# A change to a kernel

A Trainium2 kernel in raw Bass. Each change is traced through the code before it is run; then its result is given, and at the end why.

## The kernel

This version passes the check below. Parts that the changes do not touch are left out, as marked.

~~~python
import concourse.bass as bass
from concourse import mybir
from contextlib import ExitStack
class Chain:
    def __init__(self, eng, sem):
        self.eng, self.sem, self.base, self.n = eng, sem, 0, 0
    def step(self, ins):
        ins.then_inc(self.sem, 1)
        self.n += 1
    def wait(self, apart=None):
        self.eng.wait_ge(self.sem, self.base + self.n)
        if apart is not None:
            self.eng.nop().then_inc(apart, 1)
    def link(self, ins, apart=None):
        self.step(ins)
        self.wait(apart)
    def enter(self, i, per):
        self.start, self.per = self.base + self.n, per
        self.base, self.n = self.start + i * per, 0
    def leave(self, turns):
        assert self.n == self.per, f"{self.n} steps a turn, not {self.per}"
        self.base, self.n = self.start + turns * self.per, 0
# ... lines 23 to 32 stand in the diff
    ds = bass.ds
    P = 128
    B, T, D = 8, 512, 128
    NT = B * T // P
    TQ = T // P
    NH, DK = 8, 16
    VOCAB = t["emb"].shape[0]
    EPS = 1e-5
    NE, HID, TOPK = 8, 384, 2
    HT = HID // P
    FT = t["f1"].shape[2] // P
    CAP = 1024
    SH = CAP // P
# ... lines 46 to 51 stand in the diff
    ctx = ExitStack()
    with ctx:
        space = ctx
        def sb(name, shape, dt=fp32):
            return space.enter_context(nc.sbuf_tensor(name, shape, dt))
# ... lines 57 to 62 stand in the diff
        ident = sb("ident", [P, P])
        ident_r = sb("ident_r", [P, P], f32r)
        ones_row = sb("ones_row", [1, 512])
        half_neg = sb("half_neg", [P, NT])
        token_id = sb("token_id", [P, NT], i32)
        tok_b = sb("tok_b", [P, D])
        stats = sb("stats", [P, NT, 6])
        mv = sb("mv", [P, NT, 2])
        var_eps = sb("var_eps", [P, NT])
        rstd = sb("rstd", [P, NT])
        rstd2 = sb("rstd2", [P, NT])
        y = sb("y", [P, TQ, D])
        yT = sb("yT", [P, T])
        gate_w = sb("gate_w", [P, NE])
        w1, w3 = sb("w1", [P, NE, HID]), sb("w3", [P, NE, HID])
# ... lines 78 to 91 stand in the diff
        wq, wk, wv = sb("wq", [P, D]), sb("wk", [P, D]), sb("wv", [P, NG * P])
        wo = sb("wo", [P, NG, D])
        bo_row = sb("bo_row", [1, D])
# ... lines 95 to 112 left out
        lent.close()
        space = ctx
        mix_w = sb("mix_w", [P, 5, D])
        wout = sb("wout", [P, D])
# ... lines 117 to 125 stand in the diff
        fb1 = sb("fb1", [P, NE * FT])
        fb2_row = sb("fb2_row", [1, NE * D])
        bits = sb("bits", [P, 30], i32)
        same_e, before = sb("same_e", [P, P]), sb("before", [P, P])
        lent = ExitStack()
        space = lent
        x_star = sb("x_star", [P, T])
        mixed = sb("mixed", [P, 4, T])
        k1 = sb("k1", [P, T])
# ... lines 135 to 141 left out
        both = sb("both", [P, 2, T])
# ... lines 143 to 148 left out
        space = ctx
# ... lines 150 to 178 left out
        out_rows = sb("out_rows", [P, 2, TQ, D])
        s_const = sem("s_const")
        s_weights0 = sem("s_weights0")
# ... lines 182 to 187 stand in the diff
        s_var, s_rstd = sem("s_var"), sem("s_rstd")
        s_y, s_yt, s_ytc = sem("s_y"), sem("s_yt"), sem("s_ytc")
# ... lines 190 to 194 left out
        s_ctx, s_sum, s_rec, s_bc, s_cn = sem("s_ctx"), sem("s_sum"), sem("s_rec"), sem("s_bc"), sem("s_cn")
        s_o = sem("s_o")
# ... lines 197 to 203 stand in the diff
        s_mu, s_w, s_sig, s_vsum = sem("s_mu"), sem("s_w"), sem("s_sig"), sem("s_vsum")
        s_vb, s_vbc, s_kv, s_kb = sem("s_vb"), sem("s_vbc"), sem("s_kv"), sem("s_kb")
# ... lines 206 to 232 left out
        WEIGHTS0 = [(gate_w[:, :], t["gate_w"]), (w1[:, :, :], t["w1"].rearrange("e d f -> d e f")),
                    (w3[:, :, :], t["w3"].rearrange("e d f -> d e f")),
                    (w2[:, :, :, :], t["w2"].rearrange("e (k p) d -> p e k d", p=P)),
# ... lines 236 to 241 stand in the diff
            eng.wait_ge(s_phase[n], 4)
        def maxima(p, hh):
# ... lines 244 to 246 left out
        block = ctx.enter_context(nc.Block())
        @block.sync
        def _(sp):
            for dst, src in CONSTS:
# ... lines 251 to 259 stand in the diff
                sp.wait_ge(s_phase[upto], 4)
                sp.dma_start(out.rearrange("b (j p) d -> p (b j) d", p=P), h[:, :, :]).then_inc(s_out, 16)
                sp.wait_ge(s_out, 16)
                return
            sp.wait_ge(s_phase[2], 4)
            for dst, src in WEIGHTS2:
                sp.dma_start(dst, src).then_inc(s_weights2, 16)
            sp.dma_start(out.rearrange("b (j p) d -> p (b j) d", p=P), h[:, :, :]).then_inc(s_out, 16)
            rows = y_rows.rearrange("(j p) d -> p j d", p=P)
            with sp.Fori(0, B) as b:
                sp.wait_ge(s_dy, b + 1)
                sp.dma_start(rows[:, ds(b * TQ, TQ), :], y[:, :, :]).then_inc(s_ystore, 16)
            sp.wait_ge(s_lprob, 1)
            sp.dma_start(prob[:, :], lg[:, :].rearrange("e (c n) -> e c n", c=NC)).then_inc(s_spread, 16)
            def load(i):
                for par in range(2):
                    wait(sp, s_fo, 4 * i + 2 * par - 2)
                    e = 2 * i + par
                    sp.dma_start(f1[:, par, :], t["f1"][ds(e, 1), :, :].rearrange("e d f -> d (e f)"))\
                      .then_inc(s_load[par], 16)
                    sp.dma_start(f2[:, par, :, :], t["f2"][ds(e, 1), :, :].rearrange("e (k p) d -> p (e k) d", p=P))\
                      .then_inc(s_load[par], 16)
            turns(sp, NE // 2, load)
            for half in range(2):
                sp.wait_ge(s_scatter[half], 16 * TQ * NB // 2)
            sp.wait_ge(s_out, 16)
        @block.gpsimd
# ... lines 287 to 292 stand in the diff
                pool.indirect_dma_start(
                    out=h[:, j, :], out_offset=None, in_=t["emb"],
                    in_offset=bass.IndirectOffsetOnAxis(ap=token_id[:, j:j + 1], axis=0),
                    bounds_check=VOCAB - 1, oob_is_err=False).then_inc(s_emb[j // TQ], 16)
            pool.wait_ge(s_var, 1)
            pool.tensor_tensor(rstd[:, :], var_eps[:, :], half_neg[:, :], ALU.pow).then_inc(s_rstd, 1)
            pool.wait_ge(s_var, 2)
            pool.tensor_tensor(rstd2[:, :], var_eps[:, :], half_neg[:, :], ALU.pow).then_inc(s_rstd, 1)
# ... lines 301 to 309 stand in the diff
            with pool.Fori(0, B) as b:
                pool.wait_ge(s_cvar, b + 1)
                pool.tensor_tensor(rstd[:, 0:TQ], var_eps[:, 0:TQ], half_neg[:, 0:TQ], ALU.pow).then_inc(s_crstd, 1)
                def add_directions(e):
# ... lines 314 to 316 left out
                    pool.tensor_tensor(both[:, e % 2, :], fwd[:, e % 2, 0:T], bwd[:, e % 2, 1:T + 1],
                                       ALU.add).then_inc(s_both, 1)
                for e in range(DK):
# ... lines 320 to 324 left out
                    pool.tensor_tensor(kv[:, e % 2, :], k1[:, :], v_all[:, e % 2, :], ALU.mult).then_inc(s_kv, 1)
# ... lines 326 to 338 left out
            def gather(i, m):
# ... lines 340 to 349 left out
                for q in range(TQ):
                    pool.indirect_dma_start(
                        out=picked[:, m % 2, q, :], out_offset=None, in_=y_rows,
                        in_offset=bass.IndirectOffsetOnAxis(ap=now_id[:, m, q:q + 1], axis=0),
                        bounds_check=B * T - 1, oob_is_err=False).then_inc(s_gather[m % 2], 16)
# ... lines 355 to 379 left out
        def _(act_e):
            act_e.wait_ge(*consts_in)
            ch = Chain(act_e, s_act)
            with act_e.Fori(0, B) as b:
# ... lines 384 to 386 left out
                for n in range(8):
# ... lines 388 to 392 left out
                    else:
                        nc.scalar.activation(q_rows[:, p, :], bank[:, n % 2, :], ACT.Copy).then_inc(s_repc, 1)
                for u in range(NU2):
# ... lines 396 to 403 left out
                    if u % 8 == 7:
                        act_e.wait_ge(s_av, 8 * b + 4 * g + 4)
                        nc.scalar.activation(ctx_raw[:, g, :], bank[:, 1, :], ACT.Copy).then_inc(s_ctx, 1)
            phase_end(act_e, 0)
# ... lines 408 to 425 stand in the diff
            act_e.wait_ge(s_weights1, 16 * len(WEIGHTS1))
            nc.scalar.activation(keep_mu[:, :], vec1[:, 0:4], ACT.Sigmoid).then_inc(s_mu, 1)
            with act_e.Fori(0, B) as b:
                act_e.wait_ge(s_cyt, b + 1)
                nc.scalar.activation(yT[:, :], bank[:, 0, :], ACT.Copy).then_inc(s_cytc, 1)
# ... lines 431 to 444 left out
                nc.scalar.activation(decay[:, :], decay[:, :], ACT.Exp, scale=-1.0).then_inc(s_w, 1)
# ... lines 446 to 449 left out
                for e in range(DK):
# ... lines 451 to 453 left out
                    nc.scalar.activation(v_all[:, e % 2, :], bank[:, 1 + e % 2, :], ACT.Copy).then_inc(s_vbc, 1)
# ... lines 455 to 457 left out
            with act_e.Fori(0, B) as b:
                act_e.wait_ge(s_dyt, b + 1)
                nc.scalar.activation(yT[:, :], bank[:, 0, :], ACT.Copy).then_inc(s_dytc, 1)
                act_e.wait_ge(s_dl, b + 1)
                act_e.nop().then_inc(s_apart_act, 1)
                nc.scalar.activation(lg[:, ds(b * T, T)], bank[0:NE, 1, :], ACT.Copy).then_inc(s_dlc, 1)
# ... lines 464 to 468 left out
            def experts(i):
                for m in range(4):
                    n, x = 4 * i + m, m // 2
                    act_e.wait_ge(s_xt, n + 1)
                    nc.scalar.activation(pickedT[:, m % 2, :], bank[:, m % 2, :], ACT.Copy).then_inc(s_xtc, 1)
# ... lines 474 to 480 stand in the diff
        @block.vector
        def _(dve):
# ... lines 483 to 485 left out
            v.tensor_copy(ident_r[:, :], ident[:, :]).then_inc(s_setup, 1)
            v.tensor_copy(spread[:, :, :], spread_f[:, :, :]).then_inc(s_setup, 1)
            v.memset(ones_row[:, :], 1.0).then_inc(s_setup, 1)
            v.memset(max_cols[:, :, :, :].bitcast(fp32), 0.0).then_inc(s_setup, 1)
            for b in range(B):
                dve.wait_ge(s_emb[b], 16 * TQ)
                hb = h[:, TQ * b:TQ * (b + 1), :]
# ... lines 493 to 495 left out
            ch.wait()
            for j in range(NT):
                ch.step(v.bn_aggr(mv[:, j, :], stats[:, j, :]))
            ch.wait()
# ... lines 500 to 508 left out
            with dve.Fori(0, B) as b:
# ... lines 510 to 554 left out
                def divide(g):
                    dve.wait_ge(s_sum, 2 * b + g + 1)
                    ch.link(v.reciprocal(recip[:, :], bank[:, 0, g * TQ * GH:(g + 1) * TQ * GH]))
                    v.tensor_copy(recip_cols[:, :, :].rearrange("p q (a c) -> p (q a) c", a=GH),
                                  recip[:, :, None].broadcast_to([P, TQ * GH, 32])).then_inc(s_rec, 1)
                    dve.wait_ge(s_bc, 2 * b + g + 1)
                    ch.step(v.tensor_tensor(ctx_n[:, g, :], ctx_raw[:, g, :], bank[:, 2, :], ALU.mult))
                    ch.wait()
                    dve.nop().then_inc(s_cn, 1)
# ... lines 564 to 573 left out
                hb = h[:, ds(b * TQ, TQ), :]
                ch.link(v.tensor_tensor(hb, hb, bank[:, 0, :].rearrange("p (q d) -> p q d", q=TQ), ALU.add))
            ch.leave(B)
# ... lines 577 to 646 stand in the diff
            dve.wait_ge(s_weights1, 16 * len(WEIGHTS1))
            dve.wait_ge(s_mu, 1)
            v.tensor_scalar(keep_mu[:, :], keep_mu[:, :], -1.0, 1.0, ALU.mult, ALU.add).then_inc(s_setup, 1)
            v.tensor_copy(pick[:, :, :].rearrange("p e n -> p (e n)"), pick_f).then_inc(s_setup, 1)
# ... lines 651 to 657 stand in the diff
                    last = v.bn_stats(stats[:, j, :], h[:, ds(b * TQ + j, 1), :].rearrange("p a d -> p (a d)"))
                ch.link(last, apart=s_apart)
                for j in range(TQ):
                    last = v.bn_aggr(mv[:, j, :], stats[:, j, :])
                ch.link(last)
                v.tensor_scalar(var_eps[:, 0:TQ], mv[:, 0:TQ, 1], EPS, None, ALU.add).then_inc(s_cvar, 1)
# ... lines 664 to 669 left out
                for m in (3, 1, 2, 0):
                    v.scalar_tensor_tensor(mixed[:, m, :], x_star[:, :], keep_mu[:, m:m + 1], yT[:, :],
                                           ALU.mult, ALU.add).then_inc(s_mix, 1)
                dve.wait_ge(s_proj, 5 * b + 2)
                v.tensor_copy(k1[:, :], bank[:, 2, :]).then_inc(s_kv_split, 1)
# ... lines 675 to 725 left out
                hb = h[:, ds(b * TQ, TQ), :]
# ... lines 727 to 736 left out
            def normalise(b):
# ... lines 738 to 744 left out
                v.tensor_scalar(var_eps[:, 0:TQ], mv[:, 0:TQ, 1], EPS, None, ALU.add).then_inc(s_dvar, 1)
                dve.wait_ge(s_drstd, b + 1)
                wait(dve, s_dyt, b)
                wait(dve, s_ystore, 16 * b)
# ... lines 749 to 755 left out
            ch.link(v.tensor_reduce(lg_top[:, :], lg[:, :], AX, ALU.max, negate=True))
            dve.nop().then_inc(s_ltop, 1)
            dve.wait_ge(s_lexp, 1)
            ch.link(v.reciprocal(lg_sum[:, :], lg_sum[:, :]))
# ... lines 760 to 766 stand in the diff
                v.tensor_scalar(hit[:, :], prob[:, :], cand[:, :].bitcast(fp32), None, ALU.is_ge, ALU.add,
                                accum_out=count[:, :]).then_inc(s_cnt, 1)
# ... lines 769 to 776 left out
            ch.wait()
            dve.nop().then_inc(s_cnt, 1)
# ... lines 779 to 805 left out
            wide = [P, 2 * P, SH]
# ... lines 807 to 843 left out
        def _(te):
            te.wait_ge(*consts_in)
            te.wait_ge(s_setup, 4)
            mm = te.matmul
            with te.Fori(0, B) as b:
# ... lines 849 to 944 left out
                for q in range(TQ):
# ... lines 946 to 948 left out
                    last = mm(o, ones_row[:, 0:P], bo_row[:, :], start=False, stop=True)
                last.then_inc(s_o, 1)
            phase_end(te, 0)
# ... lines 952 to 996 stand in the diff
                    last = te.transpose(bank[:, 0, q * P:(q + 1) * P], y[:, q, :], ident[:, :])
                last.then_inc(s_cyt, 1)
                for n, (m, bk) in enumerate(((3, 4), (1, 2), (2, 3), (0, 1))):
                    te.wait_ge(s_mix, 4 * b + n + 1)
                    mm(bank[:, bk, :], mix_w[:, m, :], mixed[:, m, :], start=True, stop=True).then_inc(s_proj, 1)
                mm(bank[:, 5, :], mix_w[:, 4, :], yT[:, :], start=True, stop=True).then_inc(s_proj, 1)
                te.wait_ge(s_kv_split, 3 * b + 3)
                mm(bank[:, 6, :], head_ones_r[:, :], part1[:, 2, :], start=True, stop=False)
                mm(bank[:, 6, :], head_ones_r[:, :], part1[:, 3, :], start=False, stop=True).then_inc(s_vsum, 1)
# ... lines 1006 to 1099 left out
            def down_block(i, m):
                n = 4 * i + m
                x, expert = (m // 2) % 2, 2 * i + (m // 2)
                te.wait_ge(s_gelu, FT * n + FT)
                wait(te, s_wy, n - 1)
# ... lines 1105 to 1111 stand in the diff
            down_block(NE // 2, -1)
            phase_end(te, 5)
def host_layout(x):
# ... lines 1115 to 1117 left out
    D, NH, DK, T = 128, 8, 16, 512
# ... lines 1119 to 1127 left out
    for p in range(4):
        for hh in range(2):
            for d in range(DK):
                src = (2 * p + hh) * DK + d
# ... lines 1132 to 1150 left out
    tri = np.tril(np.ones((8, 8), f), -1).reshape(1, 64)
    return {
# ... lines 1153 to 1164 left out
        "gate_w": c(x["L0_ffn_gate_w"].T),
        "w1": c(x["L0_ffn_w1"].transpose(0, 2, 1)), "w3": c(x["L0_ffn_w3"].transpose(0, 2, 1)),
# ... lines 1167 to 1172 stand in the diff
                            ("mu_r", "mu_k", "mu_v", "mu_w", "decay_A", "decay_B", "decay_base", "u",
                             "gn_w", "gn_b")], axis=1)),
        "pick": pick_e.reshape(128, 2048),
# ... lines 1176 to 1178 left out
        "bits": np.tile((1 << np.arange(29, -1, -1)).astype(np.int32), (128, 1)),
        "tile_no": c(np.tile((2 * np.arange(16)[None, None, :] + np.arange(2)[:, None, None]
                              + np.zeros((2, 8, 16))).reshape(1, 256).astype(f), (128, 1))),
        "count_up": np.tile(np.arange(128, dtype=f), (128, 1)),
# ... lines 1183 to 1199 left out
~~~

## The check

Each version is built for the chip and then run in the instruction-level simulator with its race detector on. The run must end, and the outputs must be finite and agree with the reference within bounds. A version can fail by a data race, a semaphore race, a deadlock, NaN or inf, wrong values, a read of memory that it has not written, or a refusal by the build. The simulator fills memory that was never written with NaN and refuses most reads of bytes that still belong to an earlier tile. The race detector takes semaphore waits and drains, with what follows from them, as order. Queue order serves between TensorE's matmuls and transposes, except in the row-tile case below; on another engine it does not order a compute instruction's write after an earlier compute instruction's read, whatever the distance. It also counts as data races, when nothing orders them, two engines on one PSUM bank and 32-partition quadrant, reads included; two matmuls from different row tiles of one tiling mode into one bank and quadrant; and two Pool instructions in which different Q7 cores both read or both write the same 16 partitions, the cores being counted from each operand's start partition. A wait on an engine's compute instruction covers its earlier compute instructions. Most reads of SBUF or PSUM bytes last written under another tensor's name are refused, padding included.

## Change 1, to the kernel above

~~~diff
--- before.py
+++ after.py
@@ -23,10 +23,12 @@
 def wait(eng, sem, value):
     if not (isinstance(value, int) and value <= 0):
         eng.wait_ge(sem, value)
-def turns(eng, n, body):
+def turns(eng, n, body, last=False):
     body(0)
-    with eng.Fori(1, n) as i:
+    with eng.Fori(1, n - last) as i:
         body(i)
+    if last:
+        body(n - 1)
 def lm_tower(nc, t, out, upto=3):
     fp32, f32r, i32 = mybir.dt.float32, mybir.dt.float32r, mybir.dt.int32
     ALU, ACT, AX = mybir.AluOpType, mybir.ActivationFunctionType, mybir.AxisListType.X
@@ -46,6 +48,9 @@
     NB = NE * CAP // T
     bf16 = mybir.dt.bfloat16
     SHT = t["sw1"].shape[1] // P
+    XT = (TOPK * B * T // P + NE) // (2 * TQ) * (2 * TQ)
+    assert XT >= TOPK * B * T // P + NE - 1
+    XG = XT // TQ
     SCALE = DK ** -0.5
     GH = 4
     NG = NH // GH
@@ -57,6 +62,8 @@
         def sem(name):
             return ctx.enter_context(nc.semaphore(name))
         y_rows = nc.dram_tensor("y_rows", (B * T, D), fp32, kind="Internal").ap()
+        x_slots = nc.dram_tensor("x_slots", (XT * P, D), fp32, kind="Internal").ap()
+        e_slots = nc.dram_tensor("e_slots", (XT * P, D), fp32, kind="Internal").ap()
         out_flat = out.rearrange("b t d -> (b t) d")
         bank = ctx.enter_context(nc.psum_tensor("bank", [P, 8, 512], fp32))
         h = sb("h", [P, NT, D])
@@ -78,14 +85,8 @@
         w2 = sb("w2", [P, NE, HT, D])
         sw1, sw3, sw2 = sb("sw1", [P, SHT * P]), sb("sw3", [P, SHT * P]), sb("sw2", [P, SHT, D])
         tri = sb("tri", [P, NE, NE])
-        top = sb("top", [P, TQ])
-        score = sb("score", [P, TQ, NE])
-        better = sb("better", [P, TQ, NE, NE])
-        tied = sb("tied", [P, TQ, NE, NE])
-        comb = sb("comb", [P, TQ, NE])
         gated = sb("gated", [P, 2, T])
-        act = sb("act", [P, 2, SHT, T])
-        acc = sb("acc", [P, TQ, D])
+        act = sb("act", [P, SHT + 2, T])
         lent = ExitStack()
         space = lent
         vec = sb("vec", [P, 8])
@@ -117,9 +118,37 @@
         vec1 = sb("vec1", [P, 10])
         keep_mu = sb("keep_mu", [P, 4])
         pick = sb("pick", [P, DK, P], f32r)
-        pick_f = act[:, 0, 0:4, :].rearrange("p k n -> p (k n)")
+        pick_f = act[:, 0:4, :].rearrange("p k n -> p (k n)")
         head_ones = sb("head_ones", [P, P])
         head_ones_r = sb("head_ones_r", [P, P], f32r)
+        lent = ExitStack()
+        space = lent
+        y_all, yT_all = sb("y_all", [P, NT, D]), sb("yT_all", [P, B * T])
+        logit, score = sb("logit", [P, NT, NE]), sb("score", [P, NT, NE])
+        top = sb("top", [P, NT])
+        better, tied = sb("better", [P, NT, NE, NE]), sb("tied", [P, NT, NE, NE])
+        rank_e = sb("rank_e", [P, NT, NE])
+        sel = sb("sel", [P, TOPK, NT, NE])
+        chosen_e = sb("chosen_e", [P, NE, NT])
+        strict, all_ones = sb("strict", [P, P]), sb("all_ones", [P, P])
+        goes_on = sb("goes_on", [P, NE, NT])
+        total, upto_tile = sb("total", [P, NE, NT]), sb("upto_tile", [P, NE, NT])
+        place_e = sb("place_e", [P, NE, NT])
+        taken = sb("taken", [P, NE])
+        taken_i = sb("taken_i", [P, NE], i32)
+        tiles_of, tile_end, row_base = sb("tiles_of", [P, NE]), sb("tile_end", [P, NE]), sb("row_base", [P, NE])
+        picked_e = sb("picked_e", [P, TOPK, NT, NE])
+        row_f, row_id = sb("row_f", [P, TOPK, NT]), sb("row_id", [P, TOPK, NT], i32)
+        weight = sb("weight", [P, TOPK, NT])
+        tile_up = sb("tile_up", [1, XT])
+        past = sb("past", [1, XT, NE])
+        owner_f, owner = sb("owner_f", [1, XT]), sb("owner", [1, XT], i32)
+        x_rows = sb("x_rows", [P, 2, TQ, D])
+        turned = sb("turned", [P, 4, HT + 1, P])
+        e_rows = sb("e_rows", [P, 2, TQ, D])
+        back = sb("back", [P, 2, TQ, TOPK, D])
+        lent.close()
+        space = ctx
         router = sb("router", [P, NE])
         f1 = sb("f1", [P, 2, FT * P])
         f2 = sb("f2", [P, 2, FT, D])
@@ -182,6 +211,7 @@
         s_setup = sem("s_setup")
         s_emb = [sem(f"s_emb{b}") for b in range(B)]
         s_apart, s_apart_act, s_apart_pool = sem("s_apart"), sem("s_apart_act"), sem("s_apart_pool")
+        s_apart_te = sem("s_apart_te")
         s_dve, s_act, s_pool = sem("s_dve"), sem("s_act"), sem("s_pool")
         s_out = sem("s_out")
         s_phase = [sem(f"s_phase{n}") for n in range(6)]
@@ -197,7 +227,16 @@
         s_bvar, s_brstd = sem("s_bvar"), sem("s_brstd")
         s_by, s_byt, s_bytc = sem("s_by"), sem("s_byt"), sem("s_bytc")
         s_logit, s_logc, s_escore = sem("s_logit"), sem("s_logc"), sem("s_escore")
+        s_zeroed, s_cleared, s_routing = sem("s_zeroed"), sem("s_cleared"), sem("s_routing")
+        s_before, s_total, s_rows, s_owner = sem("s_before"), sem("s_total"), sem("s_rows"), sem("s_owner")
+        s_dispatch = sem("s_dispatch")
         s_gu, s_silu, s_actv, s_ye, s_yec = sem("s_gu"), sem("s_silu"), sem("s_actv"), sem("s_ye"), sem("s_yec")
+        s_xload = [sem("s_xload0"), sem("s_xload1")]
+        s_estore = [sem("s_estore0"), sem("s_estore1")]
+        s_eup, s_esilu, s_eact, s_tr, s_trc = sem("s_eup"), sem("s_esilu"), sem("s_eact"), sem("s_tr"), sem("s_trc")
+        s_edown, s_erows = sem("s_edown"), sem("s_erows")
+        s_back = [sem("s_back0"), sem("s_back1")]
+        s_added = sem("s_added")
         s_cvar, s_crstd = sem("s_cvar"), sem("s_crstd")
         s_cy, s_cyt, s_cytc, s_star = sem("s_cy"), sem("s_cyt"), sem("s_cytc"), sem("s_star")
         s_mix, s_proj, s_kv_split = sem("s_mix"), sem("s_proj"), sem("s_kv_split")
@@ -236,6 +275,8 @@
                     (sw1[:, :], t["sw1"]), (sw3[:, :], t["sw3"]),
                     (sw2[:, :, :], t["sw2"].rearrange("(k p) d -> p k d", p=P)),
                     (tri[:, :, :], t["tri"].partition_broadcast(P))]
+        ROUTING = [(strict[:, :], t["strict"]), (tile_up[:, :], t["tile_up"])]
+        zero_rows = act[:, 0:3, :].rearrange("p k n -> p (k n)")[:, 0:XT * D // 8]
         consts_in = (s_const, 16 * len(CONSTS))
         def phase_end(eng, n):
             eng.nop().then_inc(s_phase[n], 1)
@@ -251,9 +292,33 @@
                 sp.dma_start(dst, src).then_inc(s_const, 16)
             for dst, src in WEIGHTS0:
                 sp.dma_start(dst, src).then_inc(s_weights0, 16)
+            sp.wait_ge(s_zeroed, 1)
+            sp.dma_start(x_slots.rearrange("(p n r) d -> p n (r d)", p=P, n=8),
+                         zero_rows[:, None, :].broadcast_to([P, 8, XT * D // 8])).then_inc(s_cleared, 16)
             sp.wait_ge(s_phase[0], 4)
+            for dst, src in ROUTING:
+                sp.dma_start(dst, src).then_inc(s_routing, 16)
             for dst, src in WEIGHTS1[1:]:
                 sp.dma_start(dst, src).then_inc(s_weights1, 16)
+            sp.wait_ge(s_dispatch, 16 * TOPK * NT)
+            def load_rows(i, par):
+                g = 2 * i + par
+                wait(sp, s_tr, TQ * (g - 1))
+                sp.dma_start(x_rows[:, par, :, :], x_in[:, ds(g * TQ, TQ), :]).then_inc(s_xload[par], 16)
+            def store_rows(g, par):
+                sp.wait_ge(s_erows, g + 1)
+                sp.dma_start(e_out[:, ds(g * TQ, TQ), :], e_rows[:, par, :, :]).then_inc(s_estore[par], 16)
+            x_in, e_out = (a.rearrange("(t p) d -> p t d", p=P) for a in (x_slots, e_slots))
+            def tiles(i):
+                for par in range(2):
+                    load_rows(i, par)
+                    if not isinstance(i, int) or i:
+                        store_rows(2 * i + par - 2, par)
+            turns(sp, XG // 2, tiles)
+            for par in range(2):
+                store_rows(XG - 2 + par, par)
+            for par in range(2):
+                sp.wait_ge(s_estore[par], 16 * (XG // 2 + par))
             sp.wait_ge(s_phase[1], 4)
             sp.dma_start(*WEIGHTS1[0]).then_inc(s_weights1, 16)
             if upto < 3:
@@ -287,6 +352,7 @@
         def _(pool):
             pool.memset(h[:, :, :], 0.0).then_inc(s_pool, 1)
             pool.memset(half_neg[:, :], -0.5).then_inc(s_pool, 1)
+            pool.memset(zero_rows, 0.0).then_inc(s_zeroed, 1)
             pool.wait_ge(s_pool, 2)
             pool.wait_ge(*consts_in)
             for j in range(NT):
@@ -301,9 +367,30 @@
             phase_end(pool, 0)
             if upto < 1:
                 return
-            with pool.Fori(0, B) as b:
-                pool.wait_ge(s_bvar, b + 1)
-                pool.tensor_tensor(rstd[:, 0:TQ], var_eps[:, 0:TQ], half_neg[:, 0:TQ], ALU.pow).then_inc(s_brstd, 1)
+            pool.memset(all_ones[:, :], 1.0).then_inc(s_setup, 1)
+            pool.memset(goes_on[:, :, :], 1.0).then_inc(s_pool, 1)
+            pool.wait_ge(s_pool, 3)
+            pool.memset(goes_on[:, :, 0:1], 0.0).then_inc(s_setup, 1)
+            pool.wait_ge(s_bvar, 1)
+            pool.tensor_tensor(rstd[:, :], var_eps[:, :], half_neg[:, :], ALU.pow).then_inc(s_brstd, 1)
+            pool.wait_ge(s_rows, 1)
+            pool.wait_ge(s_cleared, 16)
+            for j in range(NT):
+                for k in range(TOPK):
+                    pool.indirect_dma_start(
+                        out=x_slots, out_offset=bass.IndirectOffsetOnAxis(ap=row_id[:, k, j:j + 1], axis=0),
+                        in_=y_all[:, j, :], in_offset=None, bounds_check=XT * P - 1).then_inc(s_dispatch, 16)
+            for par in range(2):
+                pool.wait_ge(s_estore[par], 16 * (XG // 2 + par))
+            for b in range(B):
+                if b >= 2:
+                    pool.wait_ge(s_added, b - 1)
+                for q in range(TQ):
+                    for k in range(TOPK):
+                        pool.indirect_dma_start(
+                            out=back[:, b % 2, q, k, :], out_offset=None, in_=e_slots,
+                            in_offset=bass.IndirectOffsetOnAxis(ap=row_id[:, k, b * TQ + q:b * TQ + q + 1], axis=0),
+                            bounds_check=XT * P - 1, oob_is_err=False).then_inc(s_back[b % 2], 16)
             phase_end(pool, 1)
             if upto < 2:
                 return
@@ -408,18 +495,42 @@
             if upto < 1:
                 return
             act_e.wait_ge(s_weights0, 16 * len(WEIGHTS0))
-            NX = 3 * NE + SHT
-            with act_e.Fori(0, B) as b:
+            for b in range(B):
                 act_e.wait_ge(s_byt, b + 1)
-                nc.scalar.activation(yT[:, :], bank[:, 0, :], ACT.Copy).then_inc(s_bytc, 1)
-                act_e.wait_ge(s_logc, b + 1)
-                nc.scalar.activation(score[:, :, :], score[:, :, :], ACT.Exp).then_inc(s_escore, 1)
-                for n in range(NX):
-                    act_e.wait_ge(s_gu, NX * b + n + 1)
-                    if n >= 2:
-                        act_e.wait_ge(s_actv, NX * b + n - 1)
-                    nc.scalar.activation(gated[:, n % 2, :], bank[:, 2 + 2 * (n % 2), :],
-                                         ACT.Silu).then_inc(s_silu, 1)
+                nc.scalar.activation(yT_all[:, b * T:(b + 1) * T], bank[:, 2 + b % 2, :], ACT.Copy).then_inc(s_bytc, 1)
+            act_e.wait_ge(s_logc, 1)
+            nc.scalar.activation(score[:, :, :], score[:, :, :], ACT.Exp).then_inc(s_escore, 1)
+            def shared(b0, b1):
+                with act_e.Fori(b0, b1) as b:
+                    for n in range(SHT):
+                        act_e.wait_ge(s_gu, SHT * b + n + 1)
+                        if n >= 2:
+                            act_e.wait_ge(s_actv, SHT * b + n - 1)
+                        nc.scalar.activation(gated[:, n % 2, :], bank[:, 2 + 2 * (n % 2), :],
+                                             ACT.Silu).then_inc(s_silu, 1)
+            def tiles(i):
+                for m in range(8):
+                    n = 8 * i + m
+                    act_e.wait_ge(s_eup, n + 1)
+                    wait(act_e, s_eact, n - 1)
+                    nc.scalar.activation(gated[:, m % 2, 0:HID], bank[:, 2 + 2 * (m % 2), 0:HID],
+                                         ACT.Silu).then_inc(s_esilu, 1)
+                    copy_turned(n, m)
+            def copy_turned(n, m):
+                act_e.wait_ge(s_tr, n + 3)
+                first = isinstance(n, int) and n < 1
+                last = isinstance(n, int) and n + 2 >= XT
+                k0, k1 = (HT if first else 0), (HT if last else HT + 1)
+                nc.scalar.activation(turned[:, m % 4, k0:k1, :].rearrange("p k n -> p (k n)"),
+                                     bank[:, 6 + m % 2, k0 * P:k1 * P], ACT.Copy).then_inc(s_trc, 1)
+            shared(0, B // 2)
+            act_e.wait_ge(s_actv, SHT * B // 2)
+            copy_turned(-2, -2)
+            copy_turned(-1, -1)
+            turns(act_e, XT // 8, tiles, last=True)
+            copy_turned(XT, XT)
+            act_e.wait_ge(s_eact, XT)
+            shared(B // 2, B)
             phase_end(act_e, 1)
             if upto < 2:
                 return
@@ -474,7 +585,7 @@
                     for k in range(FT):
                         act_e.wait_ge(s_up, FT * n + k + 1)
                         act_e.nop().then_inc(s_apart_act, 1)
-                        nc.scalar.activation(act[:, m % 2, k, :], bank[:, 2 + k, :], ACT.Gelu,
+                        nc.scalar.activation(act[:, FT * (m % 2) + k, :], bank[:, 2 + k, :], ACT.Gelu,
                                              bias=fb1[:, ds(i * 2 * FT + x * FT + k, 1)]).then_inc(s_gelu, 1)
             turns(act_e, NE // 2, experts)
             phase_end(act_e, 5)
@@ -577,70 +688,142 @@
             phase_end(dve, 0)
             if upto < 1:
                 return
-            NX = 3 * NE + SHT
             dve.wait_ge(s_weights0, 16 * len(WEIGHTS0))
+            dve.wait_ge(s_routing, 16 * len(ROUTING))
+            def row(a, j):
+                return a[:, ds(j, 1), :].rearrange("p a d -> p (a d)")
             with dve.Fori(0, B) as b:
-                ch.enter(b, 2 + 10 + NE + 1)
-                for j in range(TQ):
-                    last = v.bn_stats(stats[:, j, :], h[:, ds(b * TQ + j, 1), :].rearrange("p a d -> p (a d)"))
-                ch.link(last, apart=s_apart)
-                for j in range(TQ):
-                    last = v.bn_aggr(mv[:, j, :], stats[:, j, :])
-                ch.link(last)
-                v.tensor_scalar(var_eps[:, 0:TQ], mv[:, 0:TQ, 1], EPS, None, ALU.add).then_inc(s_bvar, 1)
-                dve.wait_ge(s_brstd, b + 1)
-                for j in range(TQ):
-                    last = v.tensor_scalar(y[:, j, :], h[:, ds(b * TQ + j, 1), :].rearrange("p a d -> p (a d)"),
-                                           mv[:, j, 0:1], rstd[:, j:j + 1], ALU.subtract, ALU.mult)
+                ch.enter(b, 1)
+                for q in range(TQ):
+                    last = v.bn_stats(row(stats, b * TQ + q), row(h, b * TQ + q))
+                ch.step(last)
+            ch.leave(B)
+            ch.wait()
+            for j in range(NT):
+                last = v.bn_aggr(mv[:, j, :], stats[:, j, :])
+            ch.link(last)
+            v.tensor_scalar(var_eps[:, :], mv[:, :, 1], EPS, None, ALU.add).then_inc(s_bvar, 1)
+            dve.wait_ge(s_brstd, 1)
+            with dve.Fori(0, B) as b:
+                for q in range(TQ):
+                    last = v.tensor_scalar(row(y_all, b * TQ + q), row(h, b * TQ + q),
+                                           mv[:, ds(b * TQ + q, 1), 0], rstd[:, ds(b * TQ + q, 1)],
+                                           ALU.subtract, ALU.mult)
                 last.then_inc(s_by, 1)
-                dve.wait_ge(s_logit, b + 1)
-                logit = bank[:, 1, 0:TQ * NE].rearrange("p (q e) -> p q e", e=NE)
-                ch.link(v.tensor_reduce(top[:, :], logit, AX, ALU.max))
-                v.tensor_tensor(score[:, :, :], logit, top[:, :, None].broadcast_to([P, TQ, NE]),
-                                ALU.subtract).then_inc(s_logc, 1)
-                dve.wait_ge(s_escore, b + 1)
-                ch.link(v.tensor_reduce(top[:, :], score[:, :, :], AX, ALU.add))
-                ch.link(v.reciprocal(top[:, :], top[:, :]))
-                ch.link(v.tensor_tensor(score[:, :, :], score[:, :, :],
-                                        top[:, :, None].broadcast_to([P, TQ, NE]), ALU.mult))
-                for q in range(TQ):
-                    other = score[:, q, None, :].broadcast_to([P, NE, NE])
-                    own = score[:, q, :, None].broadcast_to([P, NE, NE])
-                    v.tensor_tensor(better[:, q, :, :], other, own, ALU.is_gt)
-                    last = v.tensor_tensor(tied[:, q, :, :], other, own, ALU.is_equal)
-                ch.link(last)
-                for q in range(TQ):
-                    last = v.tensor_tensor(tied[:, q, :, :], tied[:, q, :, :], tri[:, :, :], ALU.mult)
-                ch.link(last)
-                ch.link(v.tensor_tensor(better[:, :, :, :].rearrange("p q e f -> p (q e f)"),
-                                        better[:, :, :, :].rearrange("p q e f -> p (q e f)"),
-                                        tied[:, :, :, :].rearrange("p q e f -> p (q e f)"), ALU.add))
-                ch.link(v.tensor_reduce(comb[:, :, :], better[:, :, :, :], AX, ALU.add))
-                ch.link(v.tensor_scalar(comb[:, :, :], comb[:, :, :], float(TOPK), None, ALU.is_lt))
-                ch.link(v.tensor_tensor(comb[:, :, :], comb[:, :, :], score[:, :, :], ALU.mult))
-                n = 0
-                for x in range(NE + 1):
-                    for k in range(HT if x < NE else SHT):
-                        dve.wait_ge(s_silu, NX * b + n + 1)
-                        if k == 0 and x >= 2:
-                            dve.wait_ge(s_ye, (NE + 1) * b + x - 1)
-                        v.tensor_tensor(act[:, x % 2, k, :], gated[:, n % 2, :], bank[:, 3 + 2 * (n % 2), :],
-                                        ALU.mult).then_inc(s_actv, 1)
-                        n += 1
-                    dve.wait_ge(s_ye, (NE + 1) * b + x + 1)
-                    ye = bank[:, 6 + x % 2, :].rearrange("p (q d) -> p q d", q=TQ)
-                    if x == NE:
-                        ch.step(v.tensor_tensor(h[:, ds(b * TQ, TQ), :], ye, acc[:, :, :], ALU.add))
-                        ch.wait()
-                        dve.nop().then_inc(s_yec, 1)
-                        continue
-                    for q in range(TQ):
-                        onto = acc[:, q, :] if x else h[:, ds(b * TQ + q, 1), :].rearrange("p a d -> p (a d)")
-                        last = v.scalar_tensor_tensor(acc[:, q, :], ye[:, q, :], comb[:, q, x:x + 1], onto,
-                                                      ALU.mult, ALU.add)
-                    ch.link(last)
-                    dve.nop().then_inc(s_yec, 1)
-            ch.leave(B)
+            wide = [P, NT, NE]
+            dve.wait_ge(s_logit, 1)
+            ch.link(v.tensor_copy(logit[:, :, :], bank[:, 1, 0:NT * NE].rearrange("p (j e) -> p j e", e=NE)))
+            ch.link(v.tensor_reduce(top[:, :], logit[:, :, :], AX, ALU.max))
+            v.tensor_tensor(score[:, :, :], logit[:, :, :], top[:, :, None].broadcast_to(wide),
+                            ALU.subtract).then_inc(s_logc, 1)
+            dve.wait_ge(s_escore, 1)
+            ch.link(v.tensor_reduce(top[:, :], score[:, :, :], AX, ALU.add))
+            ch.link(v.reciprocal(top[:, :], top[:, :]))
+            ch.link(v.tensor_tensor(score[:, :, :], score[:, :, :], top[:, :, None].broadcast_to(wide), ALU.mult))
+            pairs = [P, NT, NE, NE]
+            other, own = score[:, :, None, :].broadcast_to(pairs), score[:, :, :, None].broadcast_to(pairs)
+            v.tensor_tensor(better[:, :, :, :], other, own, ALU.is_gt)
+            ch.link(v.tensor_tensor(tied[:, :, :, :], other, own, ALU.is_equal))
+            ch.link(v.tensor_tensor(tied[:, :, :, :], tied[:, :, :, :], tri[:, None, :, :].broadcast_to(pairs),
+                                    ALU.mult))
+            ch.link(v.tensor_tensor(better[:, :, :, :].rearrange("p q e f -> p (q e f)"),
+                                    better[:, :, :, :].rearrange("p q e f -> p (q e f)"),
+                                    tied[:, :, :, :].rearrange("p q e f -> p (q e f)"), ALU.add))
+            ch.link(v.tensor_reduce(rank_e[:, :, :], better[:, :, :, :], AX, ALU.add))
+            v.tensor_scalar(chosen_e[:, :, :].rearrange("p e j -> p j e"), rank_e[:, :, :], float(TOPK), None,
+                            ALU.is_lt).then_inc(s_before, 1)
+            for k in range(TOPK):
+                last = v.tensor_scalar(sel[:, k, :, :], rank_e[:, :, :], float(k), None, ALU.is_equal)
+            ch.link(last)
+            dve.wait_ge(s_total, 1)
+            dve.wait_ge(s_setup, 6)
+            flat = "p e j -> p (e j)"
+            ch.link(v.tensor_copy(total[:, :, :].rearrange(flat), bank[:, 3, 0:NE * NT]))
+            ch.link(v.tensor_reduce(taken[:, :], total[:, :, :], AX, ALU.add))
+            ch.link(v.tensor_scalar(taken[:, :], taken[:, :], float(P - 1), None, ALU.add))
+            ch.link(v.tensor_copy(taken_i[:, :], taken[:, :]))
+            ch.link(v.tensor_scalar(taken_i[:, :], taken_i[:, :], 7, None, ALU.arith_shift_right))
+            ch.link(v.tensor_copy(tiles_of[:, :], taken_i[:, :]))
+            ch.link(v.tensor_tensor_scan(tile_end[:, :], all_ones[:, 0:NE], tiles_of[:, :], 0.0, ALU.mult, ALU.add))
+            v.tensor_tensor(row_base[:, :], tile_end[:, :], tiles_of[:, :], ALU.subtract)
+            ch.link(v.tensor_tensor(past[:, :, :], tile_up[:, :, None].broadcast_to([1, XT, NE]),
+                                    tile_end[0:1, None, :].broadcast_to([1, XT, NE]), ALU.is_ge))
+            ch.link(v.tensor_reduce(owner_f[:, :], past[:, :, :], AX, ALU.add))
+            ch.link(v.tensor_scalar(owner_f[:, :], owner_f[:, :], float(NE - 1), None, ALU.min))
+            v.tensor_copy(owner[:, :], owner_f[:, :]).then_inc(s_owner, 1)
+            ch.link(v.tensor_tensor_scan(upto_tile[:, :, :].rearrange(flat), goes_on[:, :, :].rearrange(flat),
+                                         total[:, :, :].rearrange(flat), 0.0, ALU.mult, ALU.add))
+            ch.link(v.tensor_tensor(upto_tile[:, :, :], upto_tile[:, :, :], total[:, :, :], ALU.subtract))
+            ch.link(v.tensor_tensor(place_e[:, :, :].rearrange(flat), upto_tile[:, :, :].rearrange(flat),
+                                    bank[:, 2, 0:NE * NT], ALU.add))
+            ch.link(v.scalar_tensor_tensor(place_e[:, :, :], row_base[:, :, None].broadcast_to([P, NE, NT]),
+                                           float(P), place_e[:, :, :], ALU.mult, ALU.add))
+            for k in range(TOPK):
+                last = v.tensor_tensor(picked_e[:, k, :, :], sel[:, k, :, :],
+                                       place_e[:, :, :].rearrange("p e j -> p j e"), ALU.mult)
+            ch.link(last)
+            for k in range(TOPK):
+                last = v.tensor_reduce(row_f[:, k, :], picked_e[:, k, :, :], AX, ALU.add)
+            ch.link(last)
+            v.tensor_copy(row_id[:, :, :], row_f[:, :, :]).then_inc(s_rows, 1)
+            for k in range(TOPK):
+                last = v.tensor_tensor(picked_e[:, k, :, :], sel[:, k, :, :], score[:, :, :], ALU.mult)
+            ch.link(last)
+            for k in range(TOPK):
+                last = v.tensor_reduce(weight[:, k, :], picked_e[:, k, :, :], AX, ALU.add)
+            ch.link(last)
+            def shared(b):
+                for n in range(SHT):
+                    dve.wait_ge(s_silu, SHT * b + n + 1)
+                    v.tensor_tensor(act[:, n, :], gated[:, n % 2, :], bank[:, 3 + 2 * (n % 2), :],
+                                    ALU.mult).then_inc(s_actv, 1)
+                dve.wait_ge(s_ye, b + 1)
+                hb = h[:, ds(b * TQ, TQ), :].rearrange("p q d -> p (q d)")
+                dve.nop().then_inc(s_apart, 1)
+                ch.step(v.tensor_tensor(hb, bank[:, 6, :], hb, ALU.add))
+                ch.wait()
+                dve.nop().then_inc(s_yec, 1)
+            def tiles(i):
+                for m in range(8):
+                    n = 8 * i + m
+                    if m == 2 and not (isinstance(i, int) and i == 0):
+                        rows_out(i, -1)
+                    if m == 6:
+                        rows_out(i, 0)
+                    dve.wait_ge(s_esilu, n + 1)
+                    dve.wait_ge(s_tr, n + 2)
+                    v.tensor_tensor(act[:, SHT + m % 2, 0:HID], gated[:, m % 2, 0:HID],
+                                    bank[:, 3 + 2 * (m % 2), 0:HID], ALU.mult).then_inc(s_eact, 1)
+            def rows_out(i, k):
+                par = k % 2
+                dve.wait_ge(s_edown, TQ * (2 * i + k + 1))
+                wait(dve, s_estore[par], 16 * i)
+                v.tensor_copy(e_rows[:, par, :, :].rearrange("p q d -> p (q d)"), bank[:, par, :]).then_inc(s_erows, 1)
+            dve.nop().then_inc(s_estore[1], 16)
+            dve.wait_ge(s_cleared, 16)
+            ch.enter(0, 1)
+            start1 = ch.start
+            with dve.Fori(0, B // 2) as b:
+                ch.base, ch.n = start1 + b, 0
+                shared(b)
+            turns(dve, XT // 8, tiles)
+            rows_out(XT // 8, -1)
+            base1 = start1 + B // 2
+            with dve.Fori(0, B // 2) as i:
+                ch.base, ch.n = base1 + 5 * i, 0
+                shared(B // 2 + i)
+                for par in range(2):
+                    b = 2 * i + par
+                    dve.wait_ge(s_back[par], 16 * TQ * TOPK * (i + 1))
+                    dve.nop().then_inc(s_apart, 1)
+                    for k in range(TOPK):
+                        for q in range(TQ):
+                            last = v.scalar_tensor_tensor(row(h, b * TQ + q), back[:, par, q, k, :],
+                                                          weight[:, k, ds(b * TQ + q, 1)], row(h, b * TQ + q),
+                                                          ALU.mult, ALU.add)
+                        ch.link(last, apart=s_apart)
+                    dve.nop().then_inc(s_added, 1)
+            ch.base, ch.n = base1 + 5 * (B // 2), 0
             phase_end(dve, 1)
             if upto < 2:
                 return
@@ -651,7 +834,7 @@
             v.tensor_copy(head_ones_r[:, :], head_ones[:, :]).then_inc(s_setup, 1)
             v.memset(fwd[:, :, 0:1], 0.0).then_inc(s_setup, 1)
             v.memset(bwd[:, :, T:T + 1], 0.0).then_inc(s_setup, 1)
-            dve.wait_ge(s_setup, 9)
+            dve.wait_ge(s_setup, 11)
             with dve.Fori(0, B) as b:
                 ch.enter(b, 2 + 3 + 3 + 7 + 1)
                 for j in range(TQ):
@@ -760,7 +943,7 @@
             v.tensor_scalar(lg[:, :], lg[:, :], lg_sum[:, :], None, ALU.mult).then_inc(s_lprob, 1)
             dve.wait_ge(s_spread, 16)
             dve.wait_ge(s_weights2, 16 * len(WEIGHTS2))
-            dve.wait_ge(s_setup, 11)
+            dve.wait_ge(s_setup, 13)
             with dve.Fori(0, 30) as i:
                 ch.enter(i, 3)
                 ch.link(v.tensor_tensor(cand[:, :], thr[:, :], bits[:, ds(i, 1)], ALU.bitwise_or))
@@ -952,45 +1135,104 @@
             if upto < 1:
                 return
             te.wait_ge(s_weights0, 16 * len(WEIGHTS0))
-            NX = 3 * NE + SHT
-            with te.Fori(0, B) as b:
+            te.wait_ge(s_routing, 16 * len(ROUTING))
+            for b in range(B):
                 te.wait_ge(s_by, b + 1)
+                if b >= 2:
+                    te.wait_ge(s_bytc, b - 1)
                 for q in range(TQ):
-                    last = te.transpose(bank[:, 0, q * P:(q + 1) * P], y[:, q, :], ident[:, :])
+                    last = te.transpose(bank[:, 2 + b % 2, q * P:(q + 1) * P], y_all[:, b * TQ + q, :], ident[:, :])
                 last.then_inc(s_byt, 1)
-                te.wait_ge(s_bytc, b + 1)
+            te.wait_ge(s_bytc, B)
+            for j in range(NT):
+                last = mm(bank[:, 1, j * NE:(j + 1) * NE], yT_all[:, j * P:(j + 1) * P], gate_w[:, :],
+                          start=True, stop=True)
+            last.then_inc(s_logit, 1)
+            te.wait_ge(s_before, 1)
+            te.wait_ge(s_setup, 6)
+            taken_all = chosen_e[:, :, :].rearrange("p e j -> p (e j)")
+            mm(bank[:, 2, 0:NE * NT], strict[:, :], taken_all, start=True, stop=True)
+            mm(bank[:, 3, 0:NE * NT], all_ones[:, :], taken_all, start=True, stop=True).then_inc(s_total, 1)
+            def shared(b):
+                for k in range(SHT):
+                    c = slice(k * P, (k + 1) * P)
+                    if k >= 2:
+                        te.wait_ge(s_actv, SHT * b + k - 1)
+                    g = 2 + 2 * (k % 2)
+                    yT_b = yT_all[:, ds(b * T, T)]
+                    mm(bank[:, g, :], sw1[:, c], yT_b, start=True, stop=True)
+                    mm(bank[:, g + 1, :], sw3[:, c], yT_b, start=True, stop=True).then_inc(s_gu, 1)
+                te.wait_ge(s_actv, SHT * b + SHT)
                 for q in range(TQ):
-                    last = mm(bank[:, 1, q * NE:(q + 1) * NE], yT[:, q * P:(q + 1) * P], gate_w[:, :],
-                              start=True, stop=True)
-                last.then_inc(s_logit, 1)
-                def down(x):
-                    K = HT if x < NE else SHT
-                    te.wait_ge(s_actv, NX * b + HT * x + K)
-                    if x >= 2:
-                        te.wait_ge(s_yec, (NE + 1) * b + x - 1)
-                    for q in range(TQ):
-                        for k in range(K):
-                            w = w2[:, x, k, :] if x < NE else sw2[:, k, :]
-                            last = mm(bank[:, 6 + x % 2, q * P:(q + 1) * P], act[:, x % 2, k, q * P:(q + 1) * P],
-                                      w, start=(k == 0), stop=(k == K - 1))
-                    last.then_inc(s_ye, 1)
-                n = 0
-                for x in range(NE + 1):
-                    for k in range(HT if x < NE else SHT):
-                        c = slice(k * P, (k + 1) * P)
-                        if n >= 2:
-                            te.wait_ge(s_actv, NX * b + n - 1)
-                        s = 2 + 2 * (n % 2)
-                        mm(bank[:, s, :], w1[:, x, c] if x < NE else sw1[:, c], yT[:, :], start=True, stop=True)
-                        mm(bank[:, s + 1, :], w3[:, x, c] if x < NE else sw3[:, c], yT[:, :],
-                           start=True, stop=True).then_inc(s_gu, 1)
-                        n += 1
-                    down(x)
+                    for k in range(SHT):
+                        last = mm(bank[:, 6, q * P:(q + 1) * P], act[:, k, q * P:(q + 1) * P],
+                                  sw2[:, k, :], start=(k == 0), stop=(k == SHT - 1))
+                last.then_inc(s_ye, 1)
+            def expert_of(n):
+                return te.value_load(owner[0:1, ds(n, 1)], min_val=0, max_val=NE - 1)
+            def up(n, m):
+                te.wait_ge(s_trc, n + 1)
+                te.nop().then_inc(s_apart_te, 1)
+                e = expert_of(n)
+                for a, w in enumerate((w1, w3)):
+                    last = mm(bank[:, 2 + 2 * (m % 2) + a, 0:HID], turned[:, (m - 2) % 4, HT, :],
+                              w[:, ds(e, 1), :].rearrange("p a n -> p (a n)"), start=True, stop=True)
+                last.then_inc(s_eup, 1)
+            def turn(n, m, hidden=True, rows=True):
+                if hidden:
+                    te.wait_ge(s_eact, n)
+                    for k in range(HT):
+                        last = te.transpose(bank[:, 6 + m % 2, k * P:(k + 1) * P],
+                                            act[:, SHT + (m - 1) % 2, k * P:(k + 1) * P], ident[:, :])
+                if rows:
+                    x = (m + 2) % 8
+                    if x % TQ == 0:
+                        te.wait_ge(s_xload[x // TQ], 16 * (load_turn(n, m) + 1))
+                    last = te.transpose(bank[:, 6 + m % 2, HT * P:(HT + 1) * P], x_rows[:, x // TQ, x % TQ, :],
+                                        ident[:, :])
+                last.then_inc(s_tr, 1)
+            def down(n, m):
+                te.wait_ge(s_trc, n + 4)
+                if m % TQ == 0:
+                    wait(te, s_erows, group_of(n, m) - 1)
+                te.nop().then_inc(s_apart_te, 1)
+                e = expert_of(n)
+                for k in range(HT):
+                    last = mm(bank[:, (m % 8) // TQ, (m % TQ) * P:(m % TQ + 1) * P], turned[:, (m + 1) % 4, k, :],
+                              w2[:, ds(e, 1), k, :].rearrange("p a n -> p (a n)"), start=(k == 0), stop=(k == HT - 1))
+                last.then_inc(s_edown, 1)
+            with te.Fori(0, B // 2) as b:
+                shared(b)
+            te.wait_ge(s_yec, B // 2)
+            te.wait_ge(s_owner, 1)
+            cur = {}
+            def load_turn(n, m):
+                return cur["i"] + (m + 2) // 8
+            def group_of(n, m):
+                return 2 * cur["i"] + m // TQ
+            def tiles(i):
+                cur["i"] = i
+                for m in range(8):
+                    n = 8 * i + m
+                    up(n, m)
+                    turn(n, m, hidden=not (isinstance(n, int) and n == 0), rows=not (isinstance(n, int) and n + 2 >= XT))
+                    if not (isinstance(n, int) and n < 2):
+                        down(n - 2, m - 2)
+            cur["i"] = 0
+            turn(-2, -2, hidden=False)
+            turn(-1, -1, hidden=False)
+            turns(te, XT // 8, tiles, last=True)
+            cur["i"] = XT // 8
+            turn(XT, 0, rows=False)
+            down(XT - 2, -2)
+            down(XT - 1, -1)
+            with te.Fori(B // 2, B) as b:
+                shared(b)
             phase_end(te, 1)
             if upto < 2:
                 return
             te.wait_ge(s_weights1, 16 * len(WEIGHTS1))
-            te.wait_ge(s_setup, 9)
+            te.wait_ge(s_setup, 11)
             with te.Fori(0, B) as b:
                 te.wait_ge(s_cy, b + 1)
                 for q in range(TQ):
@@ -1105,7 +1347,7 @@
                 for q in range(TQ):
                     o = bank[:, 6 + m % 2, q * P:(q + 1) * P]
                     for k in range(FT):
-                        mm(o, act[:, m % 2, k, q * P:(q + 1) * P], f2[:, x, k, :], start=(k == 0), stop=False)
+                        mm(o, act[:, FT * (m % 2) + k, q * P:(q + 1) * P], f2[:, x, k, :], start=(k == 0), stop=False)
                     last = mm(o, ones_row[:, 0:P], fb2_row[:, ds(D * expert, D)], start=False, stop=True)
                 last.then_inc(s_fo, 1)
             turns(te, NE // 2, experts)
@@ -1167,6 +1409,8 @@
         "w2": c(x["L0_ffn_w2"].transpose(0, 2, 1)),
         "sw1": c(x["L0_ffn_sw1"].T), "sw3": c(x["L0_ffn_sw3"].T), "sw2": c(x["L0_ffn_sw2"].T),
         "tri": tri.reshape(64),
+        "strict": np.triu(np.ones((128, 128), f), 1),
+        "tile_up": np.arange(72, dtype=f).reshape(1, 72),
         "mix_w": c(np.stack([x["L1_attn_" + n].T for n in ("Wr", "Wk", "Wv", "Ww", "Wg")])),
         "wout": c(x["L1_attn_Wout"].T),
         "vec1": c(np.stack([x["L1_attn_" + n].reshape(-1) for n in
~~~

### Trace

1. Hunks in the diff's order.
 - `turns` gains `last`, which peels the final trip.
 - XT, XG are added; `x_slots` and `e_slots` are new DRAM tensors.
 - `act` becomes `[P, SHT + 2, T]`; the old routing buffers and `acc` go; `pick_f` is re-sliced.
 - A new lent group holds `y_all`, `yT_all`, `logit` through `back`.
 - New semaphores: s_apart_te, s_zeroed through s_dispatch, s_xload, s_estore, s_edown, s_erows, s_back, s_added and others.
 - SP: clears `x_slots`, loads ROUTING, loads expert rows, stores `e_rows`.
 - Pool: `zero_rows`, `all_ones`, `goes_on`, one rstd, scatter dispatch, gather back.
 - ACT: `yT_all` copies from banks 2 and 3, one Exp, shared Silu, tile Silu, `copy_turned`; `act` is re-indexed in phase 5.
 - DVE: routing arithmetic reading banks 1, 2, 3; shared expert; tiles; weighted sum. Setup waits rise by 2.
 - TE: transposes, logits, two counting matmuls into banks 2 and 3, shared and per-tile experts.
 - Host: `strict` and `tile_up`.

2. Sizes. TOPK*B*T//P = 8192/128 = 64, so XT = (64+8)//8*8 = 72, and the assert needs 71. XG = 18, with 9 trips of two groups and 9 trips of eight tiles. `tile_up` on the host has 72 entries. `zero_rows` takes 72*128/8 = 1152 of 1536 columns. The `x_slots` view has 9216/(128*8) = 9 rows, and 9*128 = 1152, so both shapes are [128, 8, 1152]. The later `act` indices need 2*FT planes within SHT + 2; the shapes that set FT and SHT are not printed as numbers, so this stays open.

3. Clearing of `x_slots`. Pool writes `zero_rows` and raises s_zeroed; SP waits for it. Can anything overwrite `act` while the clear reads it? DVE is the only phase-1 writer of `act`, and it holds `dve.wait_ge(s_cleared, 16)` before its first shared turn. Pool waits for the same count before scattering. Closed.

4. s_setup. The 4 of phase 0 come from DVE; Pool adds 2 after its phase_end 0, so nobody's wait of 4 can be met by them. A wait of 6 needs all six. DVE's later increments then reach 11, matching `wait_ge(s_setup, 11)`. Consistent. `pool.wait_ge(s_pool, 3)` needs the two earlier memsets and the new one; later uses of s_pool, if any, are in omitted lines and cannot be judged.

5. Normalisation and transposes. The `bn_stats` loop has one step a turn (per = 1), then `ch.wait()`. TE transposes batch b into bank `2 + b % 2`, waiting for s_bytc b-1 from b = 2: at b = 2 it needs copy 0, which read the same bank 2. At b = 7 it needs 6, so copy 5 is out of bank 3. Before going on, `te.wait_ge(s_bytc, B)` empties both banks. Logits go to bank 1, 32*8 = 256 columns, each group one matmul. Closed.

6. Operand forms. `other` is `score[:, :, None, :]` over [P, 32, 8, 8], three free dimensions. The Trainium skill's scalar-operand page describes the `s3s3d3_tt` layout as three 3-D patterns, and its SBUF page takes partitions through a separate channel count, so three free dimensions fit. The counting matmuls are [128,128] by [128,256], one bank each. No refusal shown.

7. Counting banks. TE writes
 `mm(bank[:, 2, 0:NE * NT], strict[:, :], taken_all, ...)` and
 `mm(bank[:, 3, 0:NE * NT], all_ones[:, :], taken_all, ...).then_inc(s_total, 1)`.
 DVE waits for s_total 1 and s_setup 6, then reads bank 3 in `v.tensor_copy(total..., bank[:, 3, 0:NE * NT])`. It reads bank 2 much later, in the addition that makes `place_e`, after about ten linked instructions and both scans. Question: what keeps TE out of banks 2 and 3 until those reads are done?

8. TE's next instructions are `with te.Fori(0, B // 2) as b: shared(b)`. In `shared(0)`, k = 0 gives g = 2 + 2*0 = 2. The only wait above it is `if k >= 2: te.wait_ge(s_actv, ...)`, which k = 0 and k = 1 skip. So the first instruction is `mm(bank[:, 2, :], sw1[:, c], yT_b, start=True, stop=True)`, then `mm(bank[:, 3, :], sw3...)`, both with no wait after s_total. Their inputs are ready: s_bytc reached B before the logits, and the weights were waited for.

9. Could another wait order it? `te.wait_ge(s_owner, 1)` and `te.wait_ge(s_yec, B // 2)` stand after the shared loop. No wait on s_rows exists on TE; only Pool has one. The first TE wait that follows DVE's routing is at k = 2, `s_actv >= 1`, which comes after the k = 0 matmuls have been issued. The earlier s_before wait precedes the counting matmuls and therefore orders none of DVE's later reads. Nothing orders DVE's reads of bank 3 or bank 2 before TE's writes there.

10. The effect. TE writes bank 2 across all 512 columns and 128 partitions, covering the 256 columns that hold the counts; bank 3 likewise. The Trainium skill's PSUM page says that the hardware does not arbitrate between TensorE writing and VectorE reading one bank and quadrant, and that such an overlap raises `PSUM_COLLISION`. Even without overlap in time, `place_e` would take Silu inputs for counts and the row ids would be nonsense. The pair is unordered on every schedule, so the race detector has both accesses.

11. Later turns of `shared`. For b = 1, k = 0 the previous turn waited `s_actv >= SHT`, so DVE's and, through s_silu, ACT's reads of banks 2 to 5 are done. Bank 6 for b = 1 is written after `s_actv >= 2*SHT`; DVE raises that only after its `ch.wait()` on bank 6 of turn 0. These close; only the first entry is bare.

12. Tile pipeline. Tile t's rows are transposed at turn t-2, s_tr count t+1; SP's load of group g waits for 4*(g-1), the last tile of group g-2. At DVE m = 6 the wait is s_edown 8i+4, tile 8i+3, which TE issues at n = 8i+5 after s_eact 8i+5, raised by m = 4. `down` of tile t waits s_trc t+4, the copy of index t+1. DVE's 16 on s_estore[1] makes the total 10*16, matching `16 * (XG // 2 + par)`. For rows_out(1, -1), group 1, the wait of 16 is met by that nop, and the first store into it can only follow s_erows 2. No cycle appears.

13. Return. Back slot b % 2 at b = 2 waits for s_added 1; DVE's wait is 16*8*(i+1) for each parity, and each batch issues 4*2 gathers. Pool reads `e_slots` only after both store counts are full. Closed.

14. Weighing. The missing order between DVE's reads of the counting results in banks 3 and 2 and TE's first shared matmuls into banks 2 and 3 is certain from printed lines and lies early in phase 1. Wrong row ids would be its consequence, but the race is met first. The unseen s_pool users and the SHT/FT sizes are only possible faults. The forecast is a data race on a PSUM bank between TensorE and VectorE.

Verdict before the run: it fails with a data race (chance of passing: 4 in 100).

### Result

The version failed with a data race.

~~~text
PsumBankConflict: PSUM bank conflict (core 0): DVE READ(bank) and the earlier PE WRITE(bank) both use PSUM bank 3, partitions 0-31, and nothing orders them: the earlier instruction is PE instruction #1396 and engine DVE is only synchronized with PE instructions through #1394.
Prior Instruction I-4431 :  PE Matmult out=[dt.float32@bank_set+1536:[[4096, 128], [1, 512]]] in=[dt.float32@yT_all_set:R[PE_tmp_4428][[4096, 128], [1, 512]], dt.float32@sw3_set:[[768, 128], [1, 128]]] start_tensor_calc=True stop_tensor_calc=True tile_size=(128, 128) tile_position=(0, 0)  update:S[s_gu]++1
Current Instruction I-2606 : DVE TensorCopy wait:S[s_setup]>=6 out=[dt.float32@total_set:[[256, 128], [1, 256]]] in=[dt.float32@bank_set+1536:[[4096, 128], [1, 256]]]  update:S[s_dve]++1
Prior Instruction Traceback:
  File
~~~

## Trying a fix

Steps 7 to 9 found this: PE #1396 is the `sw3` matmul into bank 3, unordered with DVE's `total` copy, synchronized only through #1394. TE needs a wait covering bank 2's later `place_e` read too; `s_owner` precedes that read, whereas `s_rows` follows both.

~~~diff
--- before.py
+++ after.py
@@ -1202,4 +1202,5 @@
                               w2[:, ds(e, 1), k, :].rearrange("p a n -> p (a n)"), start=(k == 0), stop=(k == HT - 1))
                 last.then_inc(s_edown, 1)
+            te.wait_ge(s_rows, 1)
             with te.Fori(0, B // 2) as b:
                 shared(b)
~~~

DVE raises `s_rows` after its reads of banks 3 and 2, so the first shared matmuls now follow both. No cycle arises: DVE's path to `s_rows` needs only `s_total`, `s_setup` and earlier signals. The single increment meets the wait of 1. The printed tile, store and gather counts agree with one another; the risk left is a second fault, hidden so far, in the long tile pipeline or in unprinted users of `s_pool`. Chance of passing: 86 in 100.

The patched version passed the check.

The run confirms that one wait on `s_rows` closes both accesses, though it was not run on a chip. It cures the fault. It gives up the overlap of the k = 0 and k = 1 shared matmuls with the routing, and also holds TE through the steps after the `place_e` addition up to `row_id`, which read neither bank; an increment of its own after the `place_e` addition would be a tighter place. `te.wait_ge(s_owner, 1)` is now implied.

## Why change 1 failed

The deciding rule, stated by the check and the PSUM page, is that two engines on one bank and quadrant need an order. Before the change nothing was counted in banks 2 and 3; the logits in bank 1 were kept by `te.wait_ge(s_by, b + 1)`, which DVE raised for the next batch only after reading them. A chip would be harmed too: a colliding read mostly returns wrong data with `PSUM_COLLISION`, and an earlier overwrite destroys the counts.

The trace in hindsight. The forecast before the first run was right about the outcome and the cause. Steps 7 to 9 decided it, and they hold.

Step 2 left SHT open; the message's `sw3_set` row of 768 gives SHT = 6, so `act` has 8 planes. The runs do not print FT, but the patched version passes with its `act` indices unchanged. Step 4's doubt about later `s_pool` users rests on left-out lines; the patched version meets the check with those lines unchanged. Steps 11 to 13 closed the later shared turns, the tile pipeline and the return path, which the patched version keeps as they are.

To carry over. When results are left in a PSUM bank for an engine to read later, find the next access by a different engine to that bank and quadrant, read or write, and the wait or chain of waits that puts it after the last read. A guard such as `if k >= 2` leaves the first trips without that wait, so they need an earlier one.
